# A change to a kernel

A Trainium2 kernel in raw Bass. Each change is traced through the code before it is run; then its result is given, and at the end why.

## The inputs

From the reference program:

~~~python
kernel_name = 'mk_gnn_ffn_d1_gnn_r32_88c1e4'
~~~

The reference program's inputs, by name, type and shape:

~~~text
x: float32 [3125, 256]
src: int32 [53125]
dst: int32 [53125]
L0_gnn_weight: float32 [256, 256]
L0_gnn_bias: float32 [256]
L0_ffn_U_i: float32 [256, 256]
L0_ffn_V_i: float32 [256, 256]
L0_ffn_b_i: float32 [256]
L0_ffn_U_f: float32 [256, 256]
L0_ffn_V_f: float32 [256, 256]
L0_ffn_b_f: float32 [256]
L0_ffn_U_c: float32 [256, 256]
L0_ffn_V_c: float32 [256, 256]
L0_ffn_b_c: float32 [256]
L0_ffn_U_o: float32 [256, 256]
L0_ffn_V_o: float32 [256, 256]
L0_ffn_b_o: float32 [256]
~~~

## The kernel

This version passes the check below. Parts that the changes do not touch are left out, as marked.

~~~python
from contextlib import ExitStack
import concourse.bass as bass
from concourse import mybir
F32 = mybir.dt.float32
I32 = mybir.dt.int32
U32 = mybir.dt.uint32
F16 = mybir.dt.float16
ALU = mybir.AluOpType
ACT = mybir.ActivationFunctionType
AX_X = mybir.AxisListType.X
P = 128
EPS = 1e-5
# ... lines 13 to 18 left out
HIDDEN = 24
# ... lines 20 to 23 left out
def kernel_body(nc, x, src, dst, dst_src, w_gnn, b_gnn, U_i, V_i, b_i, U_c, V_c, b_c, U_o, V_o, b_o, out):
# ... lines 25 to 65 left out
    with ExitStack() as ctx:
# ... lines 67 to 95 left out
        before = early(EDGE_ROWS, -(-ROW_PARTS * NW // 2), F16)[:, 0:ROW_PARTS * NW].rearrange("p (q w) -> p q w", q=ROW_PARTS)
# ... lines 97 to 117 left out
        LATE_KEYS = (3, 5)
# ... lines 119 to 146 left out
        iota = sb("iota", [P, P, 2], F16)
# ... lines 148 to 193 left out
        bank = [ps(f"bank{i}", [P, 512]) for i in range(8)]
        ps_count = [bank[2], bank[3], bank[4]]
        ps_sum = [bank[0], bank[1]]
        EARLY_SUMS = 8
        def sum_bank(turn):
            return bank[7] if turn == 0 else ps_sum[turn % 2]
        ps_zT = bank[5]
        ps_early = bank[7]
        ps_g = [bank[0], bank[1]]
        ps_x = [bank[2], bank[3]]
        ps_out = [bank[4], bank[6], bank[7]]
        ps_one = bank[5]
        KEY_ROUNDS = [(0, 1), (1, 3), LATE_KEYS]
        def edges_of(n):
            b0, b1 = KEY_ROUNDS[n]
            if KEY_ROUNDS[n] == LATE_KEYS:
# ... lines 210 to 218 left out
        def edges_at(a, b):
            slot = a if b == 0 else 2 * ((b - 1) % 2) + a
            return bank[7][:, slot * P:(slot + 1) * P]
# ... lines 222 to 245 left out
        keys_ready = sem("keys_ready")
# ... lines 247 to 272 left out
        zT_hi = sem("zT_hi")
        zT_ready = sem("zT_ready")
        line_ps = sem("line_ps")
# ... lines 276 to 375 left out
        FIRST_LATER = (12, 11, 8)
        FIRST_GATES, FIRST_GATES_STEP, FIRST_TURN_LATER = 99, 4, 3
        LAST_AT = {FINISH_AT: (561, 580, 605, 630), NORM_AT: (575, 587, 622, 632), TURN_AT: (576, 588, 625, 635),
                   HIGH_AT: (577, 588, 625, 637), LOW_AT: (579, 589, 626, 634)}
        PLACES_END = 650
        def block_at(w, place):
            last = LAST_AT[place]
            if w in last:
                return BLOCKS - len(last) + last.index(w)
            if place != FINISH_AT:
                for b, later in enumerate(FIRST_LATER):
                    if w == b * BLOCKS + place + later:
                        return b
            b, rest = divmod(w - place, BLOCKS)
            first = 0 if place == FINISH_AT else len(FIRST_LATER)
            return b if rest == 0 and first <= b < BLOCKS - len(last) else None
        ROUND = 3.0 * 2.0 ** 22
        PAIRS = 11
        BATCHES = [(TB * b, TB * b + TB) for b in range(PAIRS)] + [(b, b + 1) for b in range(TB * PAIRS, BLOCKS)]
        UNITS = MT // 2
        def batch_of(b):
            return (b // TB, b % TB) if b < TB * PAIRS else (b - PAIRS * (TB - 1), 0)
        def out_group(w):
            g, i = divmod(w, WINDOWS)
            return (g * OUTS + i // HOT_WINDOWS, i % HOT_WINDOWS,
                    i % HOT_WINDOWS == HOT_WINDOWS - 1 or i == WINDOWS - 1)
        LAST_GATES = {PAIRS - 1: (580, 582, 584), PAIRS: (593, 595, 597), PAIRS + 1: (629, 630, 631),
                      PAIRS + 2: (640, 641, 642)}
        LAST_GATES_OUT = {PAIRS - 1: (581, 583, 585), PAIRS: (595, 596, 599), PAIRS + 1: (630, 631, 632),
                          PAIRS + 2: (639, 641, PLACES_END)}
        def gates_at(w, out=False):
            last = LAST_GATES_OUT if out else LAST_GATES
            def place(b, j1, u):
                if b in last:
                    return last[b][u]
                at = FIRST_GATES + FIRST_GATES_STEP * u if b == 0 else (j1 - 1) * BLOCKS + GATES_AT + GATES_STEP * u
                return at + (1 if out else 0)
            return [(b, (j0, j1), u) for b, (j0, j1) in enumerate(BATCHES) for u in range(UNITS)
                    if w == place(b, j1, u)]
        E_SEED, E_PRODUCTS, E_GATE, E_OUT, E_OUT_GATE, E_TANH, E_CELL, E_STATE = 1, 7, 8, 13, 14, 17, 18, 25
        E_LOW = 26
        LATE = 20
        LATE_O = bank[3]
        def late_parts(seed, products, gate, cell, state, **other):
            places = {E_SEED: seed, E_PRODUCTS: products, E_GATE: gate, E_CELL: cell, E_OUT: products,
                      E_OUT_GATE: gate, E_TANH: cell + 1, E_STATE: state, E_LOW: state + 1}
            return places | ({E_OUT: other["out"], E_OUT_GATE: other["out_gate"], E_TANH: other["tanh"]} if other else {})
        LATE_PARTS = {20: late_parts(571, 577, 578, 581, 585),
                      21: late_parts(586, 592, 593, 594, 596),
                      22: late_parts(594, 597, 599, 599, 601),
                      23: late_parts(601, 607, 608, 608, 612),
                      24: late_parts(633, 633, 636, 636, 641, out=636, out_gate=638, tanh=640)}
        LOW_PRODUCTS = 634
        BITS_LATE = 520
        BITS_FULL = 638
        def early_turn(w, part):
            for t in range(1, HIDDEN + 1):
                if t >= LATE:
                    at = LATE_PARTS[t][part]
                else:
                    at = (t + 3) * BLOCKS + 5 + part
                    if t == LATE - 1 and part == E_STATE:
                        at -= 4
                    if t == 1 and part < E_STATE:
                        at += FIRST_TURN_LATER
                if w == at:
                    return t
            return 0
        def early_cols(t):
            n = CHUNKS - 1 if ends_round(t) else CHUNKS
            return slice(0, n), slice(CHUNKS - n, CHUNKS)
        def z_by_pool(j):
            return j >= 11 and j % 2 == 1 or j >= 20
        def zs_pool(j):
            return sum(z_by_pool(u) for u in range(j + 1))
        def low_by_dve(t):
            return t >= BLOCKS - 4
        def lows_dve(t):
            return sum(low_by_dve(u) for u in range(t + 1))
        def lows_act(t):
# ... lines 456 to 462 stand in the diff
        assert len(HOTS_OF) == BLOCKS and sum(HOTS_OF) == OUTS
        def first_hots(j):
            return range(sum(HOTS_OF[:max(0, min(j, BLOCKS))]), sum(HOTS_OF[:max(0, min(j + 1, BLOCKS))]))
        def first_counts(j):
            return first_hots(j - HOTS_LATER)
        def windows_of(k):
            g, i = divmod(k, OUTS)
            return g * WINDOWS + min(HOT_WINDOWS * i, WINDOWS)
        def early_bank(t, m0):
            return LATE_O if t >= LATE and m0 > 0 else ps_early
        def gates_bank(unit):
            return bank[4] if unit >= PAIRS * UNITS and unit < len(BATCHES) * UNITS and unit % 2 == 0 else bank[6]
        def tiles_of(eng, one):
            one(0, 0)
            with eng.Fori(0, (EDGE_COLS - 3) // 2) as i:
                one(i * 2 + 1, 1)
                one(i * 2 + 2, 0)
            one(EDGE_COLS - 2, 1)
            one(EDGE_COLS - 1, 0)
        def uv_scale(n, u):
            return w_scale[:, 1 + u:2 + u] if n == 1 else w_half[:, u:u + 1]
        uv_parts = [(n, u, w, w16) for u, (w, w16) in enumerate(((U_sb, U16), (V_sb, V16))) for n in range(3)]
        def where_far(eng, general_blocks, rounds, outputs, first=None):
            eng.wait_ge(far_ready, 1)
            with eng.If(eng.value_load(far_i[0:1, 0:1], min_val=0, max_val=1) > 0):
                if first:
                    first()
                with eng.If(eng.value_load(open_i[0:1, 0:1], min_val=0, max_val=1) > 0):
                    general_blocks()
                if rounds:
                    with eng.Fori(0, CHUNKS) as r:
                        rounds(r * STEPS + POST, r + 1)
                if outputs:
                    outputs()
        block = ctx.enter_context(nc.Block())
        @block.sync
        def _(sp):
            x_steps = x.rearrange("(c t) d -> c t d", t=STEPS)
            x1_steps = x1_dram.rearrange("(c t) d -> c t d", t=STEPS)
            out_steps = out.rearrange("(c t) d -> c t d", t=STEPS)
            dst_by_rows = dst.rearrange("(r c) -> r c", c=EDGE_COLS)
            for p0, p1 in SPLIT:
                sp.dma_start(dst_rows[p0:p1, :], dst_by_rows[p0:p1, :]).then_inc(dst_rows_in, 16)
            def load_x(c):
                js = slice(c * X_CHUNK, (c + 1) * X_CHUNK)
                for p0, p1 in SPLIT:
                    sp.dma_start(x_sb[p0:p1, js, :], x_steps[p0:p1, js, :]).then_inc(x_in[c], 16)
            load_x(0)
            load_x(1)
            sp.wait_ge(rows_known, 1)
            load_x(2)
            sp.wait_ge(win_edges_in[0], 16)
            for c in range(3, BLOCKS // X_CHUNK):
                load_x(c)
            for in_ in win_edges_in:
                sp.wait_ge(in_, 16)
            for n, (U, V, b) in enumerate(((U_i, V_i, b_i), (U_c, V_c, b_c), (U_o, V_o, b_o))):
                sp.dma_start(U_sb[:, :, n, :], U.rearrange("(a p) h -> p a h", p=P)).then_inc(weights_in, 16)
                sp.dma_start(V_sb[:, :, n, :], V.rearrange("(a p) h -> p a h", p=P)).then_inc(weights_in, 16)
                with nc.allow_non_contiguous_dma("bias columns"):
                    sp.dma_start(gb[:, n, :], b.rearrange("(a p) -> p a", p=P)).then_inc(weights_in, 16)
            sp.wait_ge(later_set, LATER)
            sp.wait_ge(line_low_act, lows_act(BLOCKS - 1))
            sp.wait_ge(line_low_dve, lows_dve(BLOCKS - 1))
            sp.dma_start(h_dram.rearrange("(j p) f -> p j f", p=NB), line).then_inc(line_stored, 16)
            def store_x1(g):
                ts = slice(RUN * ORDER_S[g], RUN * (ORDER_S[g] + 1))
                sp.dma_start(x1_steps[:, ts, :], x_sb[:, ts, :]).then_inc(x1_stored, 16)
            for g in range(GROUPS_S):
                sp.wait_ge(x1_ready, RUN * (g + 1))
                store_x1(g)
            def store_out(t0, t1, done):
                for p0, p1 in SPLIT:
                    sp.dma_start(out_steps[p0:p1, t0:t1, :], x_sb[p0:p1, t0:t1, :]).then_inc(done, 16)
            pieces = [(0, 5), (5, 10), (10, 15), (15, 20), (20, 23), (23, 24), (24, 25)]
            for t0, t1 in pieces:
                sp.wait_ge(out_ready, HH * t1)
                store_out(t0, t1, out_done)
            def all_out():
                sp.wait_ge(out_done, 16 * len(SPLIT) * len(pieces))
# ... lines 543 to 560 left out
        def _(pool):
            later = list(range(FIRST_GROUP, GROUPS_S))
            n_later = len(later)
            nc.gpsimd.iota(row_thr[:, 0:n_later * CHUNKS], pattern=[[RUN, n_later], [STEPS, CHUNKS]],
                           base=RUN * FIRST_GROUP, channel_multiplier=0,
                           allow_small_or_imprecise_dtypes=True).then_inc(iotas, 1)
            nc.gpsimd.iota(row_thr[:, n_later * CHUNKS:NW], pattern=[[RUN, GROUPS_S - n_later], [STEPS, CHUNKS]],
                           base=0, channel_multiplier=0, allow_small_or_imprecise_dtypes=True).then_inc(iotas, 1)
            nc.gpsimd.iota(col_thr[:, 0:n_later], pattern=[[RUN, n_later]], base=RUN * FIRST_GROUP,
                           channel_multiplier=STEPS, allow_small_or_imprecise_dtypes=True).then_inc(iotas, 1)
            nc.gpsimd.iota(col_thr[:, n_later:GROUPS_S], pattern=[[RUN, GROUPS_S - n_later]], base=0,
# ... lines 572 to 579 left out
            nc.gpsimd.iota(iota[:, :, :], pattern=[[1, P], [0, 2]], base=0, channel_multiplier=0,
# ... lines 581 to 600 left out
            for b in range(WIN_BATCHES):
                pool.wait_ge(starts_known, 1 + [b < b1 for b0, b1 in KEY_ROUNDS].index(True))
                to = win_edges[:, b, :, :] if b < LATE_KEYS[0] else late_win[:, b - LATE_KEYS[0], :, :]
                pool.indirect_dma_start(
                    to.rearrange("p e a -> p (e a)"), None, dst_src,
# ... lines 606 to 620 left out
            pool.wait_ge(edges_ps, len(TURN_KEYS))
# ... lines 622 to 646 left out
            for turn in range(BLOCKS - 1):
                if turn == 3:
                    pool.wait_ge(edges_ps, len(KEY_ROUNDS))
# ... lines 650 to 714 left out
        def _(act):
            act.dma_start(w_sb[:, 0:DH * D].rearrange("p (d h) -> p d h", d=DH),
                          w_gnn.rearrange("(a p) h -> p a h", p=P)).then_inc(w_in, 16)
            with nc.allow_non_contiguous_dma("bias to every partition"):
# ... lines 719 to 730 left out
            def copy_keys(n):
                act.wait_ge(edges_ps, n + 1)
                for b in range(*KEY_ROUNDS[n]):
                    slot = 0 if b == 0 else 2 * ((b - 1) % 2)
                    nc.scalar.activation(
                        kp[:, b * OUTS:(b + 1) * OUTS, :, :].rearrange("p k a g -> p a k g"),
                        bank[7][:, slot * P:(slot + 2) * P].rearrange("p (a k g) -> p a k g", a=2, g=HOT_WINDOWS),
                        ACT.Copy).then_inc(keys_ready, 1)
            def line_high(t):
                act.wait_ge(line_ps, t + 1)
                nc.scalar.activation(line[:, t, D:2 * D], bank[t % 2][0:NB, 0:D], ACT.Copy).then_inc(line_hi, 1)
            def line_low(t):
                act.wait_ge(line_left, lows_act(t))
                nc.scalar.activation(line[:, t, 0:D], bank[t % 2][0:NB, 0:D], ACT.Copy).then_inc(line_low_act, 1)
# ... lines 745 to 771 left out
            for j in range(BLOCKS + 3):
# ... lines 773 to 780 left out
                if j < BLOCKS:
# ... lines 782 to 784 left out
                    nc.scalar.activation(zT[:, j % 3, 0, :, :],
                                         bank[5 + j % 2][:, 0:DH * NB].rearrange("p (d n) -> p d n", d=DH),
                                         ACT.Copy).then_inc(zT_hi, 1)
                if j in TURN_KEYS:
                    copy_keys(TURN_KEYS.index(j))
# ... lines 790 to 831 left out
            def early_tanh(t):
                of, to = early_cols(t)
# ... lines 834 to 836 left out
                nc.scalar.activation(tc_w[:, :, of], c_st[:, c_after(t), :, to], ACT.Tanh, scale=0.5).then_inc(e_tc, 1)
            UV_HIGH = (56, 62, 68, 74, 80, 86)
            for w in range(PLACES_END):
                if w + WINDOWS < NW:
                    counts_out(w + WINDOWS)
                if w == TURN_LATE_KEYS:
                    copy_keys(len(TURN_KEYS))
# ... lines 844 to 904 left out
                                     scale=gate_scale).then_inc(o_gate[q], 1)
            def cell_tanh(q, turn, c, c0, c1):
                act.wait_ge(c_ready[q], turn)
                nc.scalar.activation(tc[:, q, :, 0:c1 - c0], c_st[:, c, :, c0:c1], ACT.Tanh,
                                     scale=0.5).then_inc(tc_ready[q], 1)
            act.wait_ge(bits_set, 1)
            act.wait_ge(gx_ready, MT * len(BATCHES) - 2)
            seed_ig(0, at_gx(HIDDEN + 1))
            gates_out(BLOCKS - 1, 1)
            act.wait_ge(gx_ready, MT * len(BATCHES))
            seed_o(0, at_gx(HIDDEN + 1))
            seed_ig(1, at_gx(HIDDEN + 1))
            act.wait_ge(e_gate, 2 * HIDDEN)
            seed_o(1, at_gx(HIDDEN + 1))
            for t in range(HIDDEN + 1, DONE + 1):
                n = t - HIDDEN
                def next_ig(q):
                    if t < DONE:
                        act.wait_ge(ig_gate[q], n)
                        seed_ig(q, at_gx(t + 1))
                def tanh_c(q):
                    cell_tanh(q, n, c_after(t), *cols_after(t, q))
                for q in range(2):
                    gate_ig(q, n)
                    gate_o(q, n)
                    next_ig(q)
                    if t < DONE:
                        act.wait_ge(o_gate[q], n)
                        seed_o(q, at_gx(t + 1))
                    tanh_c(q)
            def general_block(j):
                act.wait_ge(z2T_ps, BLOCKS + j + 1)
                nc.scalar.activation(z2T[:, 0, 0, :, 0, :],
                                     ps_zT[:, 0:DH * NB].rearrange("p (d n) -> p d n", d=DH),
                                     ACT.Copy).then_inc(z2T_hi, 1)
                for u in range(UNITS):
                    gates_out(ORDER.index(j), 1)
            def general_blocks():
                for j in range(BLOCKS):
                    general_block(j)
                act.wait_ge(gx_ready, MT * (len(BATCHES) + BLOCKS))
                act.wait_ge(bits_set, 2)
            def run_round(done, starts):
                def seed(q, s, turn):
                    act.wait_ge(ig_gate[q], turn - 1)
                    act.sem_inc(waits_passed)
                    seed_ig(q, s)
                    act.wait_ge(o_gate[q], turn - 1)
                    act.sem_inc(waits_passed)
                    seed_o(q, s)
                def gates(q, c, turn):
                    gate_ig(q, turn)
                    gate_o(q, turn)
                    cell_tanh(q, turn, c, *COLS[q])
                first = STEPS - RUN * FIRST_GROUP
                for q in range(2):
                    seed(q, first, done + 1)
                gates(0, 1, done + 1)
                for i in range(1, RUN * FIRST_GROUP):
                    turn = done + (1 + i)
                    seed(0, first + i, turn)
                    gates(1, i % RUN, turn - 1)
                    seed(1, first + i, turn)
                    gates(0, (i + 1) % RUN, turn)
                with act.Fori(FIRST_GROUP, GROUPS_S) as s:
                    for r in range(RUN):
                        turn = s * RUN + (done + (1 + r))
                        seed(0, s * RUN + (r - RUN * FIRST_GROUP), turn)
                        gates(1, r, s * RUN + (done + r))
                        seed(1, s * RUN + (r - RUN * FIRST_GROUP), turn)
                        gates(0, (r + 1) % RUN, turn)
                gates(1, 0, done + STEPS)
            where_far(act, general_blocks, run_round, None)
        @block.tensor
        def _(pe):
            pe.wait_ge(col_set, 1)
            for k in range(ROW_PARTS):
                pe.wait_ge(before_ready, k + 1)
                for b in range(WIN_BATCHES):
                    mm = nc.tensor.matmul(bank[7][0:WIN_ROWS, b:b + 1], before[:, k, b * WIN_ROWS:(b + 1) * WIN_ROWS],
# ... lines 985 to 993 stand in the diff
                for n in range(n0, n1):
                    mm = nc.tensor.transpose(to[0:1, (n - n0) * P:(n - n0 + 1) * P], w_max[:, n:n + 1], ident[:, :])
                mm.then_inc(w_max_turned, 1)
            def spread_tops(n0, n1, to, times):
                pe.wait_ge(w_max_one, times)
                nc.tensor.matmul(to[:, 2 * P:2 * P + n1 - n0], ones_row[:, :], w_one[:, n0:n1], start=True, stop=True
                                 ).then_inc(w_max_all, 1)
            pe.wait_ge(consts, CONSTS)
            pe.wait_ge(hot_pads, 1)
            turn_tops(0, 1, bank[4], 1)
            keep_busy(WARM_TOPS)
            spread_tops(0, 1, bank[4], 1)
            keep_busy(WARM_FIRST)
            def turn_keys(n):
                b0, b1 = KEY_ROUNDS[n]
                pe.wait_ge(edges_placed, n + 1)
                if n:
                    pe.wait_ge(keys_ready, b0)
                if KEY_ROUNDS[n] == LATE_KEYS:
                    pe.wait_ge(late_pads, 1)
                for b in range(b0, b1):
                    for a in (PART, KEY):
                        mm = nc.tensor.transpose(edges_at(a, b), edge_columns(a, b), ident[:, :])
                mm.then_inc(edges_ps, 1)
            def count(w):
                group, pos, _ = out_group(w)
                if pos == 0:
                    pe.wait_ge(hot_ready, group + 1)
                if pos == 0 and group >= 3:
                    pe.wait_ge(counted, group - 2)
                ring, g = group % RING, pos
                nc.tensor.matmul(ps_count[group % 3][:, pos * KEYS:(pos + 1) * KEYS],
                                 hots[:, ring, 0, g // 2, :, g % 2], hots[:, ring, 1, g // 2, 0:KEYS, g % 2],
                                 start=True, stop=True).then_inc(count_ps, 1)
            def sums(turn, s):
                of = counts[turn // RUN % 2][:, turn % RUN, s, :]
                nc.tensor.matmul(sum_bank(turn)[:, 0:D + 1], of, line[:, s, D:2 * D + 1],
                                 start=(s == 0), stop=False, skip_group_check=True)
                return nc.tensor.matmul(sum_bank(turn)[:, 0:D], of, line[:, s, 0:D],
# ... lines 1033 to 1044 stand in the diff
                    mm.then_inc(zT_ps, 1)
                for k in first_counts(j):
                    for w in range(windows_of(k), windows_of(k + 1)):
# ... lines 1048 to 1053 stand in the diff
                        pe.wait_ge(w_split, 1)
                        pe.wait_ge(b_split, 1)
                    if t >= 2 and low_by_dve(t - 2):
                        pe.wait_ge(line_low_dve, lows_dve(t - 2))
                    elif t >= 2:
                        pe.wait_ge(line_low_act, lows_act(t - 2))
                    nc.tensor.matmul(bank[t % 2][0:NB, 0:D], ones16[:, :], b16[:, :], start=True, stop=False)
                    parts = [(d, w_part, z_part) for w_part, z_part in PRODUCTS for d in range(DH)]
                    for n, (d, w_part, z_part) in enumerate(parts):
                        mm = nc.tensor.matmul(bank[t % 2][0:NB, 0:D], zT[:, t % 3, z_part, d, :],
                                              W16[:, w_part, d, :], start=False, stop=(n == len(parts) - 1))
                    mm.then_inc(line_ps, 1)
                t = j - 3
                if t >= 0 and not low_by_dve(t):
                    pe.wait_ge(line_hi, t + 1)
# ... lines 1069 to 1074 stand in the diff
                if j == BLOCKS + 2:
                    pe.wait_ge(counted, OUTS)
                    pe.wait_ge(keys_ready, KEY_ROUNDS[len(TURN_KEYS) - 1][1])
                    pe.wait_ge(later_set, LATER)
                    pe.wait_ge(line_low_act, lows_act(EARLY_SUMS - 1))
                    pe.wait_ge(line_low_dve, lows_dve(EARLY_SUMS - 1))
                    for s in range(EARLY_SUMS):
                        sums(0, s)
            def turn_z2(t):
                pe.wait_ge(z2_ready, t + 1)
                if t >= 1:
                    pe.wait_ge(z2T_ready, t)
                for d in range(DH):
                    mm = nc.tensor.transpose(ps_zT[:, d * NB:(d + 1) * NB], z2[:, t % 2, d * P:(d + 1) * P],
                                             ident[0:NB, 0:NB])
                mm.then_inc(z2T_ps, 1)
            tile = 0
            def gates_x(n_blocks, buf, turned):
                nonlocal tile
                pe.wait_ge(z2T_hi, turned)
                if tile == 0:
                    pe.wait_ge(uv_split, 3)
                at_unit = tile // 2
                if tile >= 2:
                    pe.wait_ge(gx_ready, tile - (2 if gates_bank(at_unit) is not gates_bank(at_unit - 1) else 0))
                if at_unit == PAIRS * UNITS + 1:
                    pe.wait_ge(counted, GROUPS_S * OUTS)
                at_bank = gates_bank(at_unit)
                for n, (w_part, z_part) in enumerate(PRODUCTS):
                    if z_part == 1:
                        pe.wait_ge(z2T_ready, turned)
                    for half in range(2):
                        m = (tile + half) % MT
                        for d in range(DH):
                            mm = nc.tensor.matmul(at_bank[:, half * TB * NB:half * TB * NB + n_blocks * NB],
                                                  U16[:, w_part, d, m * P:(m + 1) * P],
                                                  z2T[:, buf, z_part, d, 0:n_blocks, :].rearrange("p s k -> p (s k)"),
                                                  start=(n + half + d == 0), stop=(n == len(PRODUCTS) - 1 and d == DH - 1),
                                                  skip_group_check=True)
                tile += 2
                mm.then_inc(gx_ps, 1)
            def early_products(t, m0, m1):
                pe.wait_ge(e_seed, 2 * t - (1 if m0 == 0 else 0))
                if m0 == 0:
                    if t == 1:
                        pe.wait_ge(e_start, 2)
                    else:
                        pe.wait_ge(e_hi, t - 1)
                if t == SHARP:
                    pe.wait_ge(uv_split, 6)
                whole_ig = t == FULL and m0 == 0
                parts = PRODUCTS[:1] if t < SHARP else PRODUCTS[:2] if t < FULL or whole_ig else PRODUCTS
                for v_part, h_part in parts:
                    mm = early_product(early_bank(t, m0), m0, m1, v_part, h_part)
                if not whole_ig:
                    mm.then_inc(e_ps, 1)
            def early_product(to, m0, m1, v_part, h_part):
                for m in range(m0, m1):
                    for d in range(HH):
                        mm = nc.tensor.matmul(to[:, (m - m0) * CHUNKS:(m - m0 + 1) * CHUNKS],
                                              V16[:, v_part, d, m * P:(m + 1) * P], h16[:, h_part, d, :], start=False,
                                              stop=(d == HH - 1), skip_group_check=True)
                return mm
            def early_low():
                pe.wait_ge(e_lo, 1)
                early_product(ps_early, 0, 2 * HH, *PRODUCTS[2]).then_inc(e_ps, 1)
            def set_bits(have=()):
                for q, (c0, c1) in enumerate(COLS):
                    for to, m in ((ps_g[q], 2 * HH), (ps_x[q], HH)):
                        if any(to is b for b in have):
                            continue
                        mm = nc.tensor.matmul(to[:, 0:m * (c1 - c0)], V16[:, 0, 0, 0:P],
                                              V16[:, 0, 0, 0:m * (c1 - c0)], start=True, stop=True)
                mm.then_inc(bits_set, 1)
            for w in range(PLACES_END):
                if w + WINDOWS < NW:
                    count(w + WINDOWS)
                if w == 26:
                    turn_tops(1, 3, ps_zT, 2)
                if w == 45:
                    spread_tops(1, 3, ps_zT, 2)
                if w == TURN_LATE_KEYS:
                    turn_keys(len(TURN_KEYS))
                if w == 108:
                    pe.wait_ge(keys_ready, WIN_BATCHES)
# ... lines 1160 to 1200 left out
            def multiply(q, m0, m1, to, part, last):
# ... lines 1202 to 1204 left out
                for m in range(m0, m1):
                    for d in range(HH):
                        mm = nc.tensor.matmul(
                            to[:, m % (2 * HH) * n:(m % (2 * HH) + 1) * n], V16[:, v_part, d, m * P:(m + 1) * P],
# ... lines 1209 to 1295 left out
        def _(dve):
# ... lines 1297 to 1311 left out
            def floor_of(to, t, n):
                link(nc.vector.tensor_scalar(to, t, 1.0 / n, -(n - 1) / (2.0 * n), ALU.mult, ALU.add))
                rounded(to)
# ... lines 1315 to 1390 left out
            def window_starts(n):
                b0, b1 = KEY_ROUNDS[n]
# ... lines 1393 to 1403 left out
            def edge_places(n):
                b0, b1 = KEY_ROUNDS[n]
# ... lines 1406 to 1419 left out
            def one_hots(k):
                if k % OUTS == 0:
                    dve.wait_ge(keys_ready, k // OUTS + 1)
# ... lines 1423 to 1426 left out
                nc.vector.tensor_tensor(hots[:, k % RING, :, :, 0:KEYS, :].rearrange("p a h n g -> p (a h) n g"),
                                        iota[:, 0:KEYS, :].unsqueeze(1).to_broadcast(of),
                                        pairs.unsqueeze(2).to_broadcast(of), ALU.is_equal).then_inc(hot_ready, 1)
            rows_ps = bank[7][0:WIN_ROWS, 0:WIN_BATCHES]
# ... lines 1431 to 1438 left out
            top(0, 1, bank[4], 1)
            chunk_stats(2, 3)
            scales(0, 1, 6, bank[4], 1)
# ... lines 1442 to 1447 left out
            def zT_low(t):
                dve.wait_ge(zT_hi, t + 1)
                nc.vector.tensor_tensor(zT[:, t % 3, 1, :, :],
                                        bank[5 + t % 2][:, 0:DH * NB].rearrange("p (d n) -> p d n", d=DH),
                                        zT[:, t % 3, 0, :, :], ALU.subtract).then_inc(zT_ready, 1)
            def line_low(t):
                dve.wait_ge(line_hi, t + 1)
                nc.vector.tensor_tensor(line[:, t, 0:D], bank[t % 2][0:NB, 0:D], line[:, t, D:2 * D],
# ... lines 1456 to 1497 left out
                    dve.wait_ge(scales_ready, 1)
                dve.wait_ge(sum_ps, turn + 1)
                number = sum_bank(turn)[0:NB, D:D + 1]
                link(nc.vector.tensor_scalar(inv[:, :], number, 1.0, w_scale[0:NB, 0:1], ALU.max, ALU.mult))
                link(nc.vector.reciprocal(inv[:, :], inv[:, :]))
                nc.vector.scalar_tensor_tensor(out=x_sb[:, j, :], in0=sum_bank(turn)[0:NB, 0:D], scalar=inv[:, 0:1],
                                               in1=x_sb[:, j, :], op0=ALU.mult, op1=ALU.add).then_inc(x1_ready, 1)
                dve.wait_ge(x1_ready, turn + 1)
                link(nc.vector.bn_stats(stats[:, j, :], x_sb[:, j, :]))
                link(nc.vector.bn_aggr(mv[:, j, :], stats[:, j, :]))
                to_root(j, j + 1).then_inc(variance_ready, 1)
            def last_root(j):
                y, t, v = rstd[:, j:j + 1], newton[:, j:j + 1], var_eps[:, j:j + 1]
                dve.wait_ge(variance_ready, BLOCKS)
                link(nc.vector.tensor_scalar(y.bitcast(I32), v.bitcast(I32), -0.5, float(RSQRT_GUESS), ALU.mult, ALU.add))
                for three in (3.0, 12.0):
                    link(nc.vector.tensor_scalar(t, y, v, y, ALU.mult, ALU.mult))
                    link(nc.vector.tensor_scalar(y, t, -three, y, ALU.add, ALU.mult))
                link(nc.vector.tensor_scalar(t, y, v, y, ALU.mult, ALU.mult))
                link(nc.vector.tensor_scalar(t, t, -0.5 / 4096.0, 1.5 / 16.0, ALU.mult, ALU.add))
                dve.wait_ge(root_ready, BLOCKS - 1)
                nc.vector.tensor_tensor(y, y, t, ALU.mult).then_inc(root_ready, 1)
            def second_norm(j, turn):
                if turn == BLOCKS - 1:
                    last_root(j)
                dve.wait_ge(root_ready, turn + 1)
                if turn >= 2:
                    dve.wait_ge(z2T_ps, turn - 1)
                nc.vector.tensor_scalar(z2[:, turn % 2, :], x_sb[:, j, :], mv[:, j, 0:1], rstd[:, j:j + 1],
                                        ALU.subtract, ALU.mult).then_inc(z2_ready, 1)
            def second_low(turn, buf, pos):
                dve.wait_ge(z2T_hi, turn + 1)
                nc.vector.tensor_tensor(z2T[:, buf, 1, :, pos, :],
                                        ps_zT[:, 0:DH * NB].rearrange("p (d n) -> p d n", d=DH),
                                        z2T[:, buf, 0, :, pos, :], ALU.subtract).then_inc(z2T_ready, 1)
            def count_covered():
                def key_test(to, value, op):
                    link(nc.vector.tensor_scalar(to.rearrange("p (k g) -> p k g", g=HOT_WINDOWS), kp[:, :, KEY, :],
                                                 value, None, op))
                key_test(inside, 0.0, ALU.is_ge)
                key_test(low_key, float(KEYS), ALU.is_lt)
                link(nc.vector.tensor_tensor(inside, inside, low_key, ALU.mult))
                nc.vector.tensor_reduce(covered[:, :], inside, AX_X, ALU.add).then_inc(covered_ready, 1)
            weights_work = {14: lambda: uv_extreme(2, V_sb),
                            15: lambda: largest(1, 3),
                            32: lambda: top(1, 3, ps_zT, 2),
                            50: lambda: scales(1, 3, 13, ps_zT, 2),
                            52: lambda: x_scales(),
                            PLACE_LATE_KEYS: lambda: edge_places(len(PLACE_KEYS)),
                            145: count_covered}
            def early_cell(t):
                dve.wait_ge(e_gate, 2 * t - 1)
                nc.vector.scalar_tensor_tensor(out=ig_w, in0=gate_w[:, 0:HH, :], scalar=1.0,
                                               in1=gate_w[:, HH:2 * HH, :], op0=ALU.add, op1=ALU.mult
                                               ).then_inc(e_ig, 1)
                dve.wait_ge(e_hc, t)
                dve.wait_ge(e_ig, t)
                of, to = early_cols(t)
                nc.vector.scalar_tensor_tensor(out=c_st[:, c_after(t), :, to], in0=hc_w[:, :, of], scalar=0.5,
                                               in1=ig_w[:, :, of], op0=ALU.mult, op1=ALU.add).then_inc(e_c, 1)
            def early_state(t):
                dve.wait_ge(e_tc, t)
                of, to = early_cols(t)
                state = nc.vector.scalar_tensor_tensor(out=h16[:, 0, :, to], in0=gate_w[:, 2 * HH:MT, of], scalar=1.0,
                                                       in1=tc_w[:, :, of], op0=ALU.add, op1=ALU.mult)
                if not ends_round(t):
                    state.then_inc(e_hi, 1)
                    return
                state.then_inc(e_start, 1)
                nc.vector.memset(h16[:, 0, :, 0:1], 0.0).then_inc(e_start, 1)
                dve.wait_ge(e_start, 4)
                nc.vector.sem_inc(e_hi, 1)
            def early_exact(t):
                if t == HIDDEN:
                    dve.wait_ge(line_stored, 16)
                to = h_after(t) if t == HIDDEN else h_start[:, :, :]
                nc.vector.scalar_tensor_tensor(out=to, in0=gate_w[:, 2 * HH:MT, :], scalar=1.0, in1=tc_w,
                                               op0=ALU.add, op1=ALU.mult).then_inc(e_h, 1)
                if t + 1 < FULL:
                    return
# ... lines 1578 to 1584 stand in the diff
                    one_hots(group + HOTS_AHEAD)
                if w in weights_work:
                    weights_work[w]()
                b = block_at(w, FINISH_AT)
                if b is not None:
                    finish(ORDER[b], b)
                b = block_at(w, NORM_AT)
                if b is not None:
                    second_norm(ORDER[b], b)
                b = block_at(w, LOW_AT)
                if b is not None:
                    batch, at_b = batch_of(b)
                    second_low(b, batch % 2, at_b)
                if w in UV_LOW:
                    n = UV_LOW[w]
                    m, u, w_from, w16 = uv_parts[n]
                    dve.wait_ge(uv_hi, n + 1)
                    nc.vector.scalar_tensor_tensor(out=w16[:, 1, :, m * H:(m + 1) * H], in0=w_from[:, :, m, :],
                                                   scalar=uv_scale(m, u),
                                                   in1=w16[:, 0, :, m * H:(m + 1) * H], op0=ALU.mult,
                                                   op1=ALU.subtract).then_inc(uv_split, 1)
                t = early_turn(w, E_CELL)
                if t:
                    early_cell(t)
                t = early_turn(w, E_STATE)
                if t:
                    early_state(t)
                t = early_turn(w, E_LOW)
                if SHARP - 1 <= t:
                    early_exact(t)
            def new_part(q, turn):
                n = COLS[q][1] - COLS[q][0]
                dve.wait_ge(hc_ready[q], turn)
                dve.wait_ge(ig_gate[q], turn)
                nc.vector.scalar_tensor_tensor(out=ig[:, q, :, 0:n], in0=gate[:, q, 0:HH, 0:n], scalar=1.0,
                                               in1=gate[:, q, HH:2 * HH, 0:n], op0=ALU.add, op1=ALU.mult
                                               ).then_inc(ig_ready[q], 1)
            def cell(q, turn, c, c0, c1):
                dve.wait_ge(ig_ready[q], turn)
                nc.vector.scalar_tensor_tensor(out=c_st[:, c, :, c0:c1], in0=hc[:, q, :, 0:c1 - c0], scalar=0.5,
                                               in1=ig[:, q, :, 0:c1 - c0], op0=ALU.mult, op1=ALU.add
                                               ).then_inc(c_ready[q], 1)
            def state(q, to, n):
                return nc.vector.scalar_tensor_tensor(out=to, in0=gate[:, q, 2 * HH:MT, 0:n], scalar=1.0,
                                                      in1=tc[:, q, :, 0:n], op0=ALU.add, op1=ALU.mult)
            def state_next(q, t):
                c0, c1 = cols_after(t, q)
                n = c1 - c0
                h = h_after(t)
                dve.wait_ge(tc_ready[q], t - HIDDEN)
                if t == DONE:
                    nc.vector.sem_inc(hi_ready[q], 1)
                    state(q, h[:, :, c0:c1], n).then_inc(h_ready[q], 1)
                    return
                if not ends_round(t):
                    state(q, h16[:, 0, :, c0:c1], n).then_inc(hi_ready[q], 1)
                    state(q, h[:, :, c0:c1], n).then_inc(h_ready[q], 1)
                    return
                dve.wait_ge(o_ps[q], t - HIDDEN)
                if q == 0:
                    counted_edge(nc.vector.memset(h16[:, 0, :, 0:1], 0.0))
                    counted_edge(state(0, h[:, :, c0:c1], n))
                    counted_edge(state(0, h16[:, 0, :, c0:c1 - 1], n - 1))
                else:
                    counted_edge(state(1, h16[:, 0, :, c0:c1], n))
                    counted_edge(nc.vector.tensor_copy(h16[:, 0, :, c0 - 1:c0], h[:, :, c0 - 1:c0]))
                dve.wait_ge(edge_set, edges_set[0])
                nc.vector.sem_inc(hi_ready[q], 1)
                if q == 0:
                    nc.vector.sem_inc(h_ready[0], 1)
                else:
                    state(1, h[:, :, c0:c1], n).then_inc(h_ready[1], 1)
            def state_low(q, t):
                c0, c1 = COLS[q]
                dve.wait_ge(h_ready[q], t - HIDDEN)
                dve.wait_ge(hi_ready[q], t - HIDDEN)
                nc.vector.tensor_tensor(h16[:, 1, :, c0:c1], h_after(t)[:, :, c0:c1], h16[:, 0, :, c0:c1],
                                        ALU.subtract).then_inc(lo_ready[q], 1)
            edges_set = [0]
            def counted_edge(ins):
# ... lines 1665 to 1731 left out
            def general_block(j):
                link(nc.vector.tensor_scalar(g_rel, g_key, -float(j * P), None, ALU.add))
                def one(e, b):
# ... lines 1735 to 1738 left out
                    nc.vector.tensor_scalar(g_hot[:, b, :], iota[0:EDGE_ROWS, :, 0], g_rel[:, bass.ds(e, 1)], None,
# ... lines 1740 to 1825 left out
~~~

## The check

Each version is built for the chip and then run in the instruction-level simulator with its race detector on. The run must end, and the outputs must be finite and agree with the reference within bounds. A version can fail by a data race, a semaphore race, a deadlock, NaN or inf, wrong values, a read of memory that it has not written, or a refusal by the build. The simulator fills memory that was never written with NaN and refuses most reads of bytes that still belong to an earlier tile.

## Change 1, to the kernel above

~~~diff
--- before.py
+++ after.py
@@ -456,7 +456,8 @@
             return t + 1 - lows_dve(t)
         PLACE_KEYS, TURN_KEYS = (4, 8), (5, 11)
         HOTS_FROM, HOTS_LATER = 6, 3
-        WARM_TOPS, WARM_FIRST, WARM_EACH = 8, 21, 1
+        WARM_TOPS, WARM_FIRST, WARM_EACH, WARM_KEYS = 8, 21, 1, 8
+        WARM_TURN, WARM_LINE = {14: 5, 15: 7}, {6: 3, 12: 4, 14: 3}
         HOTS_AHEAD = 3
         FIRST_HOTS = OUTS + HOTS_AHEAD
         HOTS_OF = [0] * HOTS_FROM + [2, 2, 1, 2, 1, 1, 1] + [2] * 11 + [0]
@@ -985,9 +986,9 @@
                                           ones_col[0:EDGE_ROWS, 0:1], start=(k + b == 0), stop=(k == ROW_PARTS - 1),
                                           skip_group_check=True)
             mm.then_inc(before_ps, 1)
-            def keep_busy(n):
+            def keep_busy(n, to=bank[3][:, 0:2 * P]):
                 for _ in range(n):
-                    nc.tensor.matmul(bank[3][:, 0:2 * P], iota[:, :, 0], iota[:, :, :].rearrange("p n g -> p (n g)"),
+                    nc.tensor.matmul(to, iota[:, :, 0], iota[:, :, :].rearrange("p n g -> p (n g)"),
                                      start=True, stop=True)
             def turn_tops(n0, n1, to, times):
                 pe.wait_ge(w_max_ready, times)
@@ -1033,12 +1034,13 @@
                                         start=False, stop=(s == BLOCKS - 1), skip_group_check=True)
             for j in range(BLOCKS + 3):
                 if j < BLOCKS:
+                    if j >= 2:
+                        pe.wait_ge(zT_ready, j - 1)
+                    keep_busy(WARM_TURN.get(j, 0), bank[5 + j % 2][:, 2 * P:4 * P])
                     if z_by_pool(j):
                         pe.wait_ge(z_pool, zs_pool(j))
                     else:
                         pe.wait_ge(z_ready, j + 1 - zs_pool(j))
-                    if j >= 2:
-                        pe.wait_ge(zT_ready, j - 1)
                     for d in range(DH):
                         mm = nc.tensor.transpose(bank[5 + j % 2][:, d * NB:(d + 1) * NB],
                                                  z[:, j % 4, d * P:(d + 1) * P], ident[0:NB, 0:NB])
@@ -1048,6 +1050,10 @@
                         count(w)
                 t = j - 2
                 if 0 <= t < BLOCKS:
+                    if j in WARM_LINE:
+                        if j > TURN_KEYS[1]:
+                            pe.wait_ge(keys_ready, KEY_ROUNDS[1][1])
+                        keep_busy(WARM_LINE[j], bank[3 if j < TURN_KEYS[1] else 7][:, 0:2 * P])
                     pe.wait_ge(zT_ready, t + 1)
                     if t == 0:
                         pe.wait_ge(later_set, 4)
@@ -1069,6 +1075,8 @@
                     nc.tensor.matmul(bank[t % 2][0:NB, 0:D], minus_one[:, :], line[:, t, D:2 * D], start=False,
                                      stop=True, skip_group_check=True).then_inc(line_left, 1)
                 if j in TURN_KEYS:
+                    if j == TURN_KEYS[0]:
+                        keep_busy(WARM_KEYS)
                     turn_keys(TURN_KEYS.index(j))
                 if j < HOTS_FROM + HOTS_LATER:
                     keep_busy(WARM_EACH)
@@ -1578,7 +1586,7 @@
                 dve.wait_ge(e_hi, t)
                 dve.wait_ge(e_h, t - SHARP + 2)
                 nc.vector.tensor_tensor(h16[:, 1, :, :], to, h16[:, 0, :, :], ALU.subtract).then_inc(e_lo, 1)
-            UV_LOW = {69: 0, 74: 1, 79: 2, 128: 3, 152: 4, 165: 5}
+            UV_LOW = {64: 0, 71: 1, 77: 2, 128: 3, 152: 4, 165: 5}
             for w in range(PLACES_END):
                 group, pos, _ = out_group(w + WINDOWS)
                 if pos == 0 and group + HOTS_AHEAD < GROUPS:
~~~

### Trace

1. Inventory of the diff.
- Constants: `WARM_KEYS` = 8, `WARM_TURN` = {14: 5, 15: 7}, `WARM_LINE` = {6: 3, 12: 4, 14: 3}. No memory is touched.
- `keep_busy` gains an output argument `to`, default `bank[3][:, 0:2 * P]`.
- In the PE `j` loop the `zT_ready` wait moves above the `z_pool`/`z_ready` wait, and warmers into `bank[5 + j % 2][:, 2 * P:4 * P]` follow it.
- Before the line product, warmers go into bank 3 (j = 6) or bank 7 (j = 12, 14), with a new `keys_ready` wait at 12 and 14.
- Before `turn_keys(0)` at j = 5, eight warmers go into bank 3.
- On DVE, `UV_LOW` places 69, 74, 79 become 64, 71, 77.

2. Are the warmer operands legal? The stationary operand is `iota[:, :, 0]`, 128 by 128 F16. The moving operand is `iota` flattened to 128 by 256. Each output is 128 by 256. Banks are `[P, 512]`, and the transposes and line products use them as fp32, so columns 256:512 end exactly at 2 KiB. One matmul stays in one bank. Pool writes `iota` early, and `pe.wait_ge(consts, CONSTS)` precedes the existing warmers, which read the same full tile. The new reads come later in the same queue. The default argument is evaluated after `bank` is built. This closes.

3. Moved wait. Before: `z_pool` or `z_ready`, then `zT_ready >= j - 1`. After: the reverse. No PE instruction lies between the two in the old text, so the transposes still start only after both. Could the order make a cycle? PE signals nothing between them, and a queue that needs both conditions stops until both hold whichever comes first. The new warmers carry no increment and need nothing further. No cycle arises.

4. Warmers in banks 5 and 6. At j = 14 the output is bank 5, at j = 15 bank 6. The last content of bank 5 is the transpose of j = 12. It is read by ACT (`zT[:, j % 3, 0, ...]`, then `zT_hi`) and by DVE `zT_low(12)`, which waits `zT_hi >= 13` and increments `zT_ready` to 13. PE waits `zT_ready >= 13` before the warmers, so both readers are done. At j = 15 the value is 14 and covers block 13 in bank 6. Had the wait stayed below the warmers, PE writing against an ACT or DVE read would be a collision even at other columns, by bank and quadrant in the Trainium skill's "PSUM — Partial Sum Buffer". The move prevents exactly that.

5. Do these warmers damage data in the same bank? `start=True` clears bits over the bank and keeps data; the transposes of block 14 come after. The skill's TensorE page has matmuls start and complete in program order. `zT_ps` is attached to the last transpose, so readers see finished values. The readers take `0:DH * NB`. If that reached past column 256, the later transposes would still overwrite it. Closed by queue order.

6. Warmers in bank 3. `ps_count[1]` is bank 3. When does the first count arrive? `first_counts(j)` is `first_hots(j - 3)`, and `HOTS_OF` has six zeros, so the first counts are at j = 9. The new ones are at j = 5 and 6. The existing `keep_busy(WARM_EACH)` runs for j < 9, so the last bank 3 warmer is still that of j = 8, and the bit state left there for the counts is unchanged. The other named users, `LATE_O` and `ps_x[1]`, belong to the `w` loop or later. No reader exists at j = 5 or 6 in the printed lines.

7. Warmers in bank 7, j = 12. `TURN_KEYS` is (5, 11). At j = 5 batch 0 goes to slots 0 and 1; at j = 11 batches 1 and 2 go to slots 0 to 3. ACT `copy_keys(0)` raises `keys_ready` to 1, and `copy_keys(1)` raises it by one for each of batches 1 and 2, to 3. The new wait is `keys_ready >= KEY_ROUNDS[1][1]` = 3, so every key read of bank 7 has completed before the overwrite. At j = 14 the same value holds and no new turn happened, since the third round is in the `w` loop. `rows_ps`, the DVE read of bank 7, belongs before the keys are placed: `window_starts` leads to the gather and to `edges_placed`, which `turn_keys(0)` waits on. `keys_ready` is raised only by ACT in the printed lines, so no other increment can meet the wait.

8. Can the new wait deadlock? PE at j = 12 needs ACT to finish `copy_keys(1)`, in ACT's j = 11 after its zT copy. That needs `zT_ps` of block 11 and `edges_ps` = 2, both signalled by PE at j = 11. PE has by then also issued line product 9 and the `line_left` matmul of t = 8 if ACT owns it. ACT lines 773 to 780 are left out. The loop bound `BLOCKS + 3` gives a last t of 24 at j - 3, so line work at j - 2 or j - 3 fits, asking at most for line 9 at j = 11. A request for line 10 ahead of the copy would close a cycle, and no printed line makes one. The counts of PE j = 12 are issued before the new wait, so ACT work on them is not blocked by it.

9. What of bits and data in bank 7 afterwards? `sums(0, 0)` at j = 27 has `start=True` over `0:D + 1` and clears the whole bank. The early products with `start=False` therefore meet the same bits as before. The warmer result is a finite product of iota values and nothing reads it. Banks 5 and 6 likewise get further zT transposes from j = 16 and 17. The line group in `bank[t % 2]` opens after the warmers and lies in bank 0 or 1, so no open accumulation group is cut.

10. `UV_LOW`. Entries 0, 1, 2 are the three parts of U. DVE waits `uv_hi >= 1, 2, 3`, raised in ACT order at places 56, 62, 68; the new DVE places are 64, 71, 77. Does ACT at 68 need DVE beyond 77? Its counts need one-hots that DVE issues three groups ahead, and the other work shown is keyed to its own place. No backward dependence appears. The scales in `w_scale` come from `scales(1, 3, ...)` at w = 50 and those in `w_half` from `x_scales()` at w = 52, still earlier. The order 0, 1, 2 of `uv_split` is kept, and PE asks for 3 at the first gates, place 99.

11. Could the earlier write of the low half of `U16` meet an overlay? The allocation lines are left out. The tensor's high half is already written from place 56, and no printed reader of other data in it lies between places 64 and 79. Nothing shown supports a fault.

12. Weighing. No race, illegal operand or lost value was found. The riskiest new access is the overwrite of bank 7 at j = 12 against ACT's key copies. It is closed by `pe.wait_ge(keys_ready, KEY_ROUNDS[1][1])`, value 3. The remaining doubt is in the unseen ACT lines of that wait and in the unseen memory map. The forecast is a pass.

Verdict before the run: it passes the check (chance of passing: 90 in 100).

### Result

The version passed the check. It also gave the right result on a Trainium2 chip.

## Why change 1 passed

A near version failed with a data race:

~~~text
PsumBankConflict: PSUM bank conflict (core 0): Activation READ(bank5) and the earlier PE WRITE(bank5) both use PSUM bank 5, partitions 0-31, and nothing orders them: the earlier instruction is PE instruction #120 and engine Activation is only synchronized with PE instructions through #117.
Prior Instruction I-5800 :  PE Matmult out=[dt.float32@bank5_set+256:[[512, 128], [1, 256]]] in=[dt.float16@iota_set:[[256, 128], [1, 256]], dt.float16@iota_set:[[256, 128], [2, 128]]] start_tensor_calc=True stop_tensor_calc=True tile_size=(128, 128) tile_position=(0, 0) 
[cut]
~~~

From that version to this one:

~~~diff
--- before.py
+++ after.py
@@ -1051,5 +1051,8 @@
                 t = j - 2
                 if 0 <= t < BLOCKS:
-                    keep_busy(WARM_LINE.get(j, 0), bank[5 + j % 2][:, 2 * P:4 * P])
+                    if j in WARM_LINE:
+                        if j > TURN_KEYS[1]:
+                            pe.wait_ge(keys_ready, KEY_ROUNDS[1][1])
+                        keep_busy(WARM_LINE[j], bank[3 if j < TURN_KEYS[1] else 7][:, 0:2 * P])
                     pe.wait_ge(zT_ready, t + 1)
                     if t == 0:
~~~

The easiest place to break is the set of warmers before the line product, issued after the same trip's transposes. At j = 6, 12 and 14 those transposes fill bank 5, and `mm.then_inc(zT_ps, 1)` lets ACT read it. The near version put its warmers in `bank[5 + j % 2][:, 2 * P:4 * P]`, bank 5 again, with nothing ordering them against ACT's copy into `zT`. The message names the PE write at `bank5_set+256`, PE instruction #120, and an Activation read synchronized only through #117. Three warmers after #117 fit `WARM_LINE[6]` = 3, so the trip is likely j = 6. Disjoint columns do not help: the rule, in the message and in the Trainium skill's PSUM page, is by bank and 32-partition quadrant.

This version uses bank 3 at j = 6, before the first count at j = 9. At j = 12 and 14 it uses bank 7, behind `pe.wait_ge(keys_ready, KEY_ROUNDS[1][1])`, value 3, which `copy_keys` reaches only after its last read of batches 1 and 2.

The other warmers, `WARM_TURN` at j = 14 and 15, do write banks 5 and 6. They stand before the transposes and after `pe.wait_ge(zT_ready, j - 1)`. DVE meets that count only after ACT's `zT_hi` and its own read of the block two trips back.

The trace in hindsight. The forecast was right. Steps 4 and 7 decided it: `zT_ready` at 13 and 14 frees banks 5 and 6, and `keys_ready` at 3 frees bank 7. Step 6 closes bank 3, with the first counts at j = 9. Step 4 explains the hazard for the warmers before the transposes; the trace never says why the line warmers avoid the bank just transposed, which is the near version's fault. Step 7 on `rows_ps`, step 8 on the ACT lines, step 10 on `w_half` and step 11 on the memory map rested partly on left-out lines. The passing check settles the doubts of steps 8 and 11 for the simulator, and the chip run gave the right result.

To carry over. When dummy matmuls are added to keep TensorE busy, check for each place whether another engine may still read any part of the output's bank in the same quadrants. A matmul issued after the increment that releases a reader, into the bank and quadrants being read, needs a wait that covers that read (directly or through another engine, as `zT_ready` does here) or another bank, even at disjoint columns.
